# A change to a kernel

A Trainium2 kernel in raw Bass. Each change is traced through the code before it is run; then its result is given, and at the end why.

## The inputs

The reference program's inputs, by name, type and shape:

~~~text
x: float32 [32, 64, 128]
ctx_1024: float32 [32, 64, 128]
mask_1x1xSxS2_fk1: float32 [1, 1, 64, 64]
L0_attn_W_in: float32 [128, 2320]
L0_attn_conv_w: float32 [256, 4]
L0_attn_conv_b: float32 [256]
L0_attn_delta_param: float32 [16]
L0_attn_W_gate: float32 [128, 256]
L0_attn_norm_w: float32 [256]
L0_attn_W_out: float32 [256, 128]
L0_xattn_Wq: float32 [128, 128]
L0_xattn_bq: float32 [128]
L0_xattn_Wk: float32 [128, 128]
L0_xattn_bk: float32 [128]
L0_xattn_Wv: float32 [128, 128]
L0_xattn_bv: float32 [128]
L0_xattn_Wo: float32 [128, 128]
L0_xattn_bo: float32 [128]
L0_ffn_w_gate: float32 [16, 128]
L0_ffn_w1_e: float32 [16, 64, 128]
L0_ffn_w3_e: float32 [16, 64, 128]
L0_ffn_w2_e: float32 [16, 128, 64]
L0_ffn_w1_s: float32 [128, 128]
L0_ffn_w3_s: float32 [128, 128]
L0_ffn_w2_s: float32 [128, 128]
L1_attn_w_qkv: float32 [128, 384]
L1_attn_w_out: float32 [128, 128]
L1_attn_b_out: float32 [128]
L1_xattn_Wq: float32 [128, 128]
L1_xattn_Wkv: float32 [128, 256]
L1_xattn_Wout: float32 [128, 128]
L1_xattn_bout: float32 [128]
L1_ffn_proj_w: float32 [8, 128]
L1_ffn_proj_b: float32 [8]
L1_ffn_expert_bias: float32 [8]
L1_ffn_fc1_w: float32 [8, 256, 128]
L1_ffn_fc1_b: float32 [8, 256]
L1_ffn_fc2_w: float32 [8, 128, 256]
L1_ffn_fc2_b: float32 [8, 128]
L1_ffn_sh1_w: float32 [512, 128]
L1_ffn_sh1_b: float32 [512]
L1_ffn_sh2_w: float32 [128, 512]
L1_ffn_sh2_b: float32 [128]
~~~

## The kernel

This version passes the check below. Parts that the changes do not touch are left out, as marked.

~~~python
from contextlib import ExitStack
import concourse.bass as bass
from concourse import mybir
F32 = mybir.dt.float32
BF16 = mybir.dt.bfloat16
I32 = mybir.dt.int32
ALU = mybir.AluOpType
ACT = mybir.ActivationFunctionType
AX = mybir.AxisListType.X
P = 128
SEQ = 64
TOKENS = 2048
CHUNK = 512
NCH = TOKENS // CHUNK
TILES = CHUNK // P
# ... lines 16 to 19 left out
STAGES = 6
# ... lines 21 to 23 left out
def _program(nc, ctx, dram, out, where_c, where_w):
    def sb(name, shape, dt=F32):
        return ctx.enter_context(nc.sbuf_tensor("sb_" + name, shape, dt))
    def sem(name):
        return ctx.enter_context(nc.semaphore(name))
    bank = [ctx.enter_context(nc.psum_tensor(f"bank{k}", [P, 512], F32)) for k in range(8)]
    xT = sb("xT", [P, TOKENS])
    ctxT = sb("ctxT", [P, TOKENS])
    const_sb = sb("consts", [P, sum(n for _, n in where_c.values())])
    skip0 = where_w[0]["wcT"][0] + where_w[0]["wcT"][1]
    w_sb = [sb(f"w{n}", [P, sum(k for _, k in w.values()) - (0 if n else skip0)]) for n, w in enumerate(where_w)]
    def const(name):
        a, n = where_c[name]
        return const_sb[:, a:a + n]
    def w(stage, name):
        a, n = where_w[stage][name]
        a -= 0 if stage else skip0
        return w_sb[stage][:, a:a + n]
    ident, centre, mean = const("ident"), const("centre"), const("mean")
    xs = sb("xs", [P, CHUNK])
    resid = sb("resid", [P, CHUNK])
    sq = sb("sq", [P, CHUNK])
    lnv = sb("lnv", [P, CHUNK])
    rstd = sb("rstd", [P, CHUNK])
    s_x0 = sem("first_x_loaded")
    s_x_in = sem("other_x_loaded")
    s_w = [sem(f"weights{n}_loaded") for n in range(STAGES)]
# ... lines 51 to 53 left out
    s_resid = sem("resid_ready")
    s_cen = sem("centred")
    s_sq = sem("squares_ready")
    s_var = sem("variance_ready")
    s_lnv = sem("log_variance_ready")
    s_rstd = sem("rstd_ready")
    s_x = sem("x_ready")
    s_xs = sem("x_copied")
    def wait(eng, s, value):
        if isinstance(value, int) and value <= 0:
            return
        eng.wait_ge(s, value + 1 if any(s is one_ahead for one_ahead in (s_x, s_lnv, s_cen, s_t1, s_zt)) else value)
    def settled(eng):
        eng.wait_ge(s_const, 16)
    def cols(c):
        return xT[:, bass.ts(c, CHUNK)] if isinstance(c, int) else xT[:, bass.ds(c * CHUNK, CHUNK)]
# ... lines 70 to 72 left out
    def norm_pe_centre(pe, t):
        wait(pe, s_resid, t + 1)
        pe.matmul(bank[6][:], centre, resid[:], start=True, stop=True).then_inc(s_cen, 1)
# ... lines 76 to 84 stand in the diff
        wait(act, s_var, t + 1)
        act.activation(lnv[:], bank[7][:], ACT.Ln, bias=eps_ln[:]).then_inc(s_lnv, 1)
# ... lines 87 to 96 stand in the diff
        return None
    no_pre = no_tail
    def is_first(c):
        return isinstance(c, int) and c == 0
    def is_last(c):
        return isinstance(c, int) and c == NCH - 1
    def run(eng, fronts, pres, tails):
        hook = nothing
        for front, pre, tail in zip(fronts, pres, tails):
            front(0, hook, lambda piece: pre(1, piece))
            with eng.Fori(1, NCH - 1) as c:
                front(c, lambda part: tail(c - 1, part), lambda piece: pre(c + 1, piece))
            front(NCH - 1, lambda part: tail(NCH - 2, part), nothing)
# ... lines 110 to 115 stand in the diff
    s_eps = sem("eps_set")
    s_prep = sem("operands_prepared")
    arena = sb("arena", [P, 24624])
    def carve(start):
        at = [start]
        def take(n):
            at[0] += n
            assert at[0] <= 24624, at[0]
            return arena[:, at[0] - n:at[0]]
# ... lines 125 to 142 left out
    xa = take(2 * CHUNK).rearrange("p (m k n) -> p m k n", m=2, k=TILES)
    xbd = take(TILES * NH * 32).rearrange("p (k h b d) -> p k h b d", k=TILES, h=NH, b=2)
    gt = take(TILES * 4 * SEQ).rearrange("p (k j t) -> p k j t", k=TILES, j=4)
    yg = take(TILES * 4 * SEQ).rearrange("p (k j t) -> p k j t", k=TILES, j=4)
    ysq = take(TILES * 4 * SEQ).rearrange("p (k j t) -> p k j t", k=TILES, j=4)
# ... lines 148 to 157 left out
    rows_of = const("rows_of").rearrange("p (b n) -> p b n", b=2)
# ... lines 159 to 162 left out
    s_dtc = sem("dt_chain")
# ... lines 164 to 175 left out
    def seqs(ap, b):
        return ap.rearrange("p (k b t) -> p k b t", k=TILES, b=2)[:, :, b, :]
    spare = sb("spare", [P, 8])
    s_zt = sem("logits_stored")
    ysum2 = rms_r.rearrange("p (k j t) -> p k j t", k=TILES, j=2)
    ysum1 = rms_l[:, 0:TILES * SEQ].rearrange("p (k t) -> p k t", k=TILES)
# ... lines 182 to 192 left out
    qb, kb, bo1, mneg = sb("qb", [P, 4]), sb("kb", [P, 4]), sb("bo1", [P, 1]), sb("mneg", [P, SEQ])
    ones64 = const("ones64").rearrange("p (i r) -> p i r", i=2)
    s_p1, s_bv = sem("attn_operands"), sem("wo_bv")
# ... lines 196 to 236 left out
    head_spread = const("head_spread").rearrange("p (k n) -> p k n", k=4)
# ... lines 238 to 256 left out
    ones128 = const("ones128").rearrange("p (j r) -> p j r", j=4)
# ... lines 258 to 300 left out
    s2v, f2v = w(5, "s2").rearrange("p (m n) -> p m n", m=4), w(5, "f2").rearrange("p (i n) -> p i n", i=16)
# ... lines 302 to 307 left out
    def _(sync):
        for dst, name in ((wbT, "wbT"), (wcT, "wcT")):
            a, n = where_w[0][name]
            sync.dma_start(dst, dram["w0"][:, a:a + n].rearrange("p (h n) -> p h n", n=P)).then_inc(s_bc, 16)
        sync.dma_start(xT[:, 0:CHUNK], dram["x"][:, 0:CHUNK]).then_inc(s_x0, 16)
        sync.dma_start(w_sb[0][:], dram["w0"][:, skip0:]).then_inc(s_w[0], 16)
# ... lines 314 to 316 left out
        for n in range(1, STAGES):
            sync.dma_start(w_sb[n][:], dram[f"w{n}"]).then_inc(s_w[n], 16)
        for c in range(NCH):
            wait(sync, s_x, NCH * (STAGES - 1) + c + 1)
            sync.dma_start(out[:, bass.ts(c, CHUNK)], xT[:, bass.ts(c, CHUNK)]).then_inc(s_out, 16)
# ... lines 322 to 327 stand in the diff
            pool.wait_ge(s_dtc, 4)
            pool.wait_ge(s_const, 16)
        def front0(c, hook, nxt):
            if not is_first(c):
                hook(0)
            for k in range(TILES):
                wait(pool, s_l, 8 * c + 2 * k - 2)
                a = la[:, 4 * c + k, :] if isinstance(c, int) else la[:, bass.ds(4 * c + k, 1), :].rearrange("p a h -> p (a h)")
# ... lines 336 to 341 stand in the diff
                wait(pool, s_t1, c)
                pool.tensor_tensor(ysum2, ysq[:, :, 0:2, :], ysq[:, :, 2:4, :], ALU.add).then_inc(s_ys, 1)
                wait(pool, s_ys, 2 * c + 1)
                pool.tensor_tensor(ysum1, ysum2[:, :, 0, :], ysum2[:, :, 1, :], ALU.add).then_inc(s_ys, 1)
        def front1(c, hook, nxt):
            if is_first(c):
                hook(0)
                pool.wait_ge(s_y, TILES * NCH)
# ... lines 350 to 356 left out
        def pre3(c, piece):
            if piece == 4:
# ... lines 359 to 361 left out
                pool.tensor_tensor(win, win, winv3.unsqueeze(2).to_broadcast([P, 2, 4, P]), ALU.mult).then_inc(s_wn, 1)
# ... lines 363 to 393 left out
    def _(act):
# ... lines 395 to 401 left out
        def dt_steps():
            act.wait_ge(s_dtc, 2)
# ... lines 404 to 409 left out
        def front0(c, hook, nxt):
# ... lines 411 to 437 left out
            for q in range(2):
                wait(act, s_gp, 2 * c + q + 1)
                wait(act, s_yg, 2 * c)
                act.activation(gt[:, :, 2 * q:2 * q + 2, :].rearrange("p k j t -> p j k t"),
                               bank[2 + q][:].rearrange("p (j k t) -> p j k t", j=2, k=TILES), ACT.Tanh,
                               scale=0.5).then_inc(s_gt, 1)
            for m in range(2):
                wait(act, s_tr, 2 * c + m + 1)
                wait(act, s_y, 4 * c)
                for b in range(2):
                    r = slice(64 * b, 64 * b + 64)
                    act.activation(xbd[r, :, 8 * m:8 * m + 8, b, :],
                                   bank[4 + m][r, :].rearrange("p (k h d) -> p k h d", k=TILES, h=8), ACT.Copy,
# ... lines 451 to 455 left out
            for q in range(2):
                wait(act, s_yg, 2 * c + q + 1)
                wait(act, s_ss, c)
                act.activation(ysq[:, 2 * q:2 * q + 2], yg[:, 2 * q:2 * q + 2], ACT.Square).then_inc(s_ysq, 1)
        def tail0(c, part):
            if part == 0:
# ... lines 462 to 464 left out
                act.activation(rms_l, bank[6][:], ACT.Ln, scale=1.0 / 256, bias=eps_rms[:]).then_inc(s_rl, 1)
# ... lines 466 to 472 stand in the diff
            if piece == 0:
                wait(act, s_s, 8 * c)
                wait(act, s_kp, c + 1)
                for j in range(4):
                    act.activation(kx[:, :, j, :], bank[2][:].rearrange("p (b t) -> p b t", b=SEQS), ACT.Identity,
                                   scale=const("inner")[:, j:j + 1], bias=kb[:, j:j + 1]).then_inc(s_kx, 1)
            if piece == 1:
                wait(act, s_pv, 4 * c)
                for q, bk in enumerate((5, 0)):
                    wait(act, s_vp, 2 * c + q + 1)
                    for h2 in range(2):
                        for i in range(2):
                            r, o = slice(64 * h2, 64 * h2 + 64), 16 * i + 8 * h2
                            act.activation(vx[r, 4 * q:4 * q + 4, i, :, o:o + 8],
                                           bank[bk][r, :].rearrange("p (b g r) -> p b g r", b=4, g=4)[:, :, :, o:o + 8],
# ... lines 488 to 494 stand in the diff
                pre1(0, 1)
# ... lines 496 to 524 left out
        def tail1(c, part):
            if part == 1:
                norm_act_square(act, NCH + c)
# ... lines 528 to 563 left out
        def tail2(c, part):
            if part == 1:
                norm_act_square(act, 2 * NCH + c)
            if part == 2:
                norm_act_rstd(act, 2 * NCH + c)
        def pre3(c, piece):
            if piece == 0:
                for n, dst in enumerate((lq, lk[:, :, 2:2 + SEQ])):
# ... lines 572 to 574 left out
                    act.activation(dst, src, ACT.Copy, scale=128.0 ** -0.5 if n == 0 else 1.0).then_inc(s_c3, 1)
# ... lines 576 to 580 left out
            if piece == 2:
                for n, (a, b) in enumerate(((0, 4), (4, 6))):
# ... lines 583 to 620 left out
        def pre4(c, piece):
            if piece < 2:
# ... lines 623 to 625 left out
                for j in range(4):
                    act.activation(kx4[:, 4 * n:4 * n + 4, j, :], bank[n][:].rearrange("p (b t) -> p b t", b=4), ACT.Copy,
                                   scale=const("inner")[:, j:j + 1]).then_inc(s_kx4, 1)
# ... lines 629 to 665 left out
        def front5a(c, hook, nxt):
# ... lines 667 to 670 left out
            for n in range(4):
# ... lines 672 to 674 left out
                if is_first(c) and n == 0:
                    wait(act, s_zt, NCH)
# ... lines 677 to 699 left out
        def tail5(c, part):
            if part == 1:
                norm_act_square(act, 5 * NCH + c)
# ... lines 703 to 708 left out
    def _(dve):
        def setup_dve():
            dve.memset(eps_ln[:], LN_EPS).then_inc(s_eps, 1)
            dve.memset(eps_rms[:], RMS_EPS).then_inc(s_eps, 1)
            dve.memset(one[:], 1.0).then_inc(s_dtc, 1)
            for n, ahead in enumerate((s_x, s_lnv, s_cen, s_t1, s_zt)):
                dve.memset(spare[:, n:n + 1], 0.0).then_inc(ahead, 1)
            dve.wait_ge(s_const, 16)
            dve.wait_ge(s_w[0], 16)
            for dst, name in ((ident_bf, "ident"), (acausal_bf, "acausal"), (acausal128_bf, "acausal128"),
                              (sel16_bf, "sel16"), (sel8_bf, "sel8")):
                dve.tensor_copy(dst[:], const(name))
# ... lines 721 to 730 left out
            dve.tensor_tensor(dtz[:], dt, w(0, "delta").unsqueeze(1).to_broadcast([P, NH, NH]), ALU.add).then_inc(s_dtc, 1)
            dve.wait_ge(s_dte, 4)
            dve.scalar_tensor_tensor(out=dtz[:], in0=dtz[:], scalar=0.0, in1=dtl[:], op0=ALU.max, op1=ALU.add)\
               .then_inc(s_dtc, 1)
            dve.wait_ge(s_dtc, 3)
            dve.scalar_tensor_tensor(out=la[:], in0=la[:], scalar=-1.0, in1=dtz[:], op0=ALU.mult, op1=ALU.mult)\
               .then_inc(s_dtc, 1)
        def front0(c, hook, nxt):
            wait(dve, s_g, 8 * c)
            settled(dve)
            dve.tensor_copy(xs[:], cols(c)).then_inc(s_xs, 1)
# ... lines 742 to 771 left out
            for u in range(8):
# ... lines 773 to 776 left out
                dve.tensor_tensor(Ms[k % 2][:, 8 * half:8 * half + 8, :],
                                  bank[4 + half][:].rearrange("p (h t) -> p h t", h=8), Ls[half], ALU.mult)\
# ... lines 779 to 785 stand in the diff
                wait(dve, s_rms, c + 1)
                wait(dve, s_cen, c)
                dve.tensor_tensor(resid[:], bank[7][:], rms_r, ALU.mult).then_inc(s_t1, 1)
                wait(dve, s_t1, c + 1)
# ... lines 790 to 796 stand in the diff
                wait(dve, s_vp, 2 * c)
                settled(dve)
                dve.tensor_copy(cdup, ctx_c.rearrange("p (b t) -> p b t", b=SEQS).unsqueeze(2)
                                .to_broadcast([P, SEQS, 2, SEQ])).then_inc(s_cd, 1)
            if piece in (1, 2):
                wait(dve, s_s, 8 * c)
                wait(dve, s_qp, c + 1)
                for g in (0, 1) if piece == 1 else (2, 3):
                    dve.tensor_scalar(qg[:, g, :], bank[4][:], const("group")[:, g:g + 1], qb[:, g:g + 1], ALU.mult,
                                      ALU.add).then_inc(s_qg, 1)
        def front1(c, hook, nxt):
# ... lines 808 to 819 stand in the diff
                hook(0)
            def masked(u):
                wait(dve, s_s, 8 * c + u + 1)
                wait(dve, s_tp, 8 * c + u - 2)
                dve.tensor_tensor(prob[u % 3].rearrange("p (h t) -> p h t", h=8),
                                  bank[2 + u % 3][:].rearrange("p (h t) -> p h t", h=8),
                                  mneg[:].unsqueeze(1).to_broadcast([P, 8, SEQ]), ALU.add).then_inc(s_ms, 1)
            def maxima(u):
                wait(dve, s_ms, 8 * c + u + 1)
                dve.tensor_reduce(rowmax[u % 3][:], prob[u % 3].rearrange("p (h t) -> p h t", h=8), AX, ALU.max).then_inc(s_mx, 1)
            def less_max(u):
                wait(dve, s_mx, 8 * c + u + 1)
                s = prob[u % 3].rearrange("p (h t) -> p h t", h=8)
                dve.tensor_tensor(s, s, rowmax[u % 3][:].unsqueeze(2).to_broadcast([P, 8, SEQ]), ALU.subtract).then_inc(s_sb, 1)
# ... lines 834 to 854 left out
                    nxt(1)
        def tail1(c, part):
# ... lines 857 to 865 stand in the diff
        def routing(c):
            done = [0]
# ... lines 868 to 872 left out
            def b4(ap, n):
                return ap.unsqueeze(2).to_broadcast([P, ap.shape[1], n])
# ... lines 875 to 896 left out
            other = g4.unsqueeze(2).to_broadcast([P, 4, 4, 4])
            mine = g4.unsqueeze(3).to_broadcast([P, 4, 4, 4])
# ... lines 899 to 903 left out
            step(dve.tensor_tensor(gbv, gbv, const("below4").unsqueeze(1).to_broadcast([P, 4, 16]), ALU.mult))
# ... lines 905 to 909 left out
            step(dve.tensor_reduce(cnt[:], ga[:].rearrange("p k g o -> p (k g) o"), AX, ALU.add))
# ... lines 911 to 929 left out
            fourth = m8[:, :, 3:4].to_broadcast([P, 4, 16])
# ... lines 931 to 934 left out
            step(dve.tensor_reduce(ngt[:], gt2[:], AX, ALU.add))
# ... lines 936 to 960 left out
            step(dve.tensor_reduce(wsum[:], wsel[:], AX, ALU.add))
# ... lines 962 to 990 left out
        def pre2(c, piece):
            if piece == 0:
                wait(dve, s_x, NCH + c + 1)
                wait(dve, s_lg, c)
                settled(dve)
                dve.tensor_copy(xs[:], cols(c)).then_inc(s_xs, 1)
            if piece == 1:
                chain[0] = routing(c)
        def front2(c, hook, nxt):
            if is_first(c):
                dve.wait_ge(s_w[2], 16)
# ... lines 1002 to 1034 left out
            advance(R_OPS)
        def tail2(c, part):
# ... lines 1037 to 1043 stand in the diff
                norm_dve_scale(dve, t, c)
        def pre3(c, piece):
            if piece == 0:
# ... lines 1047 to 1049 left out
                for o in range(6):
                    k = lk[:, :, o:o + 63:2].unsqueeze(3).to_broadcast([P, SEQS, SEQ // 2, 2])
                    dve.tensor_tensor(qk[:, o].rearrange("p (b m i) -> p b m i", b=SEQS, i=2), q, k, ALU.mult)\
                       .then_inc(s_qk, 1)
            if piece == 1:
                wait(dve, s_hs_read, 2 * c + 2)
                for n, a in enumerate((2, 0)):
                    dve.tensor_reduce(wmax[:, n], sco[:, a:a + 4, :].rearrange("p o n -> p n o"), AX, ALU.max).then_inc(s_wm, 1)
            if piece == 2:
                wait(dve, s_sp, 6 * c)
                for n, a in enumerate((2, 0)):
                    wait(dve, s_wm, 2 * c + n + 1)
                    dve.tensor_tensor(win[:, n], sco[:, a:a + 4, :], wmax[:, n].unsqueeze(1).to_broadcast([P, 4, P]),
                                      ALU.subtract).then_inc(s_wx, 1)
            if piece == 3:
                for n in range(2):
                    wait(dve, s_we, 2 * c + n + 1)
                    dve.tensor_reduce(wden[:, n], win[:, n].rearrange("p o n -> p n o"), AX, ALU.add).then_inc(s_ws, 1)
        def front3(c, hook, nxt):
# ... lines 1069 to 1077 left out
            for n in range(6):
# ... lines 1079 to 1083 left out
                v = lv[:, :, o:o + 63:2].unsqueeze(3).to_broadcast([P, SEQS, SEQ // 2, 2])
# ... lines 1085 to 1093 left out
                hook(1)
        def tail3(c, part):
# ... lines 1096 to 1104 stand in the diff
                norm_dve_scale(dve, t, c)
        def pre4(c, piece):
            if piece == 0:
                ctx_c = ctxT[:, bass.ts(c, CHUNK)] if isinstance(c, int) else ctxT[:, bass.ds(c * CHUNK, CHUNK)]
                wait(dve, s_v4, 2 * c)
                wait(dve, s_x, 3 * NCH + c + 1)
                for i, src in enumerate((ctx_c, cols(c))):
                    settled(dve)
                    dve.tensor_copy(xcat[:, :, i, :], src.rearrange("p (b t) -> p b t", b=SEQS)).then_inc(s_xc, 1)
            else:
                wait(dve, s_q4, c + 1)
                wait(dve, s_s4, 16 * c)
                for g in range(4):
                    dve.tensor_scalar(qg4[:, g, :], bank[5][:], const("group")[:, g:g + 1], None, ALU.mult).then_inc(s_qg4, 1)
        def front4(c, hook, nxt):
# ... lines 1120 to 1123 left out
            def maxima(u):
                wait(dve, s_s4, 16 * c + u + 1)
                wait(dve, s_sb4, 16 * c + u - 1)
                dve.tensor_reduce(rowmax4[u % 2][:], bank[(5, 0, 1)[u % 3]][:].rearrange("p (j t) -> p j t", j=4), AX,
                                  ALU.max).then_inc(s_mx4, 1)
            def less_max(u):
                wait(dve, s_mx4, 16 * c + u + 1)
                wait(dve, s_tp4, 16 * c + u - 3)
                dve.tensor_tensor(prob4[u % 4].rearrange("p (j t) -> p j t", j=4),
                                  bank[(5, 0, 1)[u % 3]][:].rearrange("p (j t) -> p j t", j=4),
                                  rowmax4[u % 2][:].unsqueeze(2).to_broadcast([P, 4, P]), ALU.subtract).then_inc(s_sb4, 1)
# ... lines 1135 to 1156 left out
                    nxt(1)
        def tail4(c, part):
# ... lines 1159 to 1171 stand in the diff
                z = zt[:, TILES * c:TILES * (c + 1), :] if isinstance(c, int) else zt[:, bass.ds(c * TILES, TILES), :]
                dve.tensor_tensor(z, bank[6][:, 0:TILES * 8].rearrange("p (k e) -> p k e", e=8),
                                  w(5, "br").unsqueeze(1).to_broadcast([P, TILES, 8]), ALU.add).then_inc(s_zt, 1)
        def prepare5():
# ... lines 1176 to 1181 left out
            for dst, src in ((ones_bf, "ones"), (earlier_bf, "earlier")):
                step(dve.tensor_copy(dst, const(src)), more=True)
            for t in (eq5, ra5, rb5, cumA, cumB):
                step(dve.memset(t, 0.0), more=True)
# ... lines 1186 to 1191 stand in the diff
            step(dve.tensor_tensor(b2r[0:24, :], b2r[0:24, :], b2p[0:24, 1, :], ALU.subtract))
            step(dve.tensor_copy(b2p[0:24, 2, :], b2r[0:24, :]), more=True)
            assert n[0] == PREP_OPS
        def weights5():
# ... lines 1196 to 1201 left out
            def by(ap):
                return ap.unsqueeze(2).to_broadcast([P, 16, E5])
# ... lines 1204 to 1207 left out
            step(dve.tensor_tensor(sg5, sg5, w(5, "be").unsqueeze(1).to_broadcast([P, 16, E5]), ALU.add))
            step(dve.tensor_scalar(sg5, sg5, 1e-12, None, ALU.max))
            step(dve.tensor_reduce(tm5, sg5, AX, ALU.max))
            step(dve.reciprocal(ti5, tm5))
            step(dve.tensor_tensor(sg5, sg5, by(ti5), ALU.mult))
            step(dve.tensor_reduce(tm5, sg5, AX, ALU.add))
# ... lines 1214 to 1217 left out
            second = m85[:, :, 1:2].to_broadcast([P, 16, E5])
            step(dve.tensor_tensor(tmp5, sg5, second, ALU.is_gt), more=True)
            step(dve.tensor_tensor(eq5[:, :, 4:], sg5, second, ALU.is_equal))
            step(dve.tensor_reduce(tm5, tmp5, AX, ALU.add), more=True)
# ... lines 1222 to 1229 left out
            step(dve.tensor_reduce(tm5, wt5, AX, ALU.add))
# ... lines 1231 to 1233 left out
        def search(it):
            done = SEARCH_OPS * it + 1
            by_e = cand.bitcast(F32).unsqueeze(1).to_broadcast([P, 16, E5])
# ... lines 1237 to 1240 left out
            with nc.allow_low_precision("counts up to 16"):
                dve.tensor_reduce(npart, ge5.rearrange("p k e -> p e k"), AX, ALU.add).then_inc(s_part, 1)
# ... lines 1243 to 1252 left out
        def front5a(c, hook, nxt):
# ... lines 1254 to 1261 left out
            else:
                for n in range(8):
# ... lines 1264 to 1270 stand in the diff
            def step(ins, more=False):
                ins.then_inc(s_se, 1)
# ... lines 1273 to 1275 left out
            thrb = thr.bitcast(F32).unsqueeze(1).to_broadcast([P, 16, E5])
# ... lines 1277 to 1279 left out
            with nc.allow_low_precision("counts up to 16"):
                dve.tensor_reduce(npart, tmp5.rearrange("p k e -> p e k"), AX, ALU.add).then_inc(s_rk, 1)
# ... lines 1282 to 1292 left out
            step(dve.tensor_tensor(kw5, bank[5][:, P:2 * P].rearrange("p (k e) -> p k e", e=E5),
                                   room.unsqueeze(1).to_broadcast([P, 16, E5]), ALU.is_lt))
# ... lines 1295 to 1321 left out
                    hook(1)
        def tail5(c, part):
# ... lines 1324 to 1330 stand in the diff
            if part == 1:
                norm_dve_scale(dve, t, c)
# ... lines 1333 to 1336 left out
    def _(pe):
# ... lines 1338 to 1346 left out
        def dt_products():
            pe.wait_ge(s_x_in, 16)
            pe.wait_ge(s_w[0], 16)
# ... lines 1350 to 1353 left out
        def front0(c, hook, nxt):
            for h in range(NH):
# ... lines 1356 to 1363 left out
                pe.matmul(bank[h % 2][:], KT[:, h, :], cols(c), start=True, stop=True).then_inc(s_v, 1)
# ... lines 1365 to 1370 left out
                if h == 5:
                    wait(pe, s_L, 8 * c)
                    for m in range(2):
                        pe.matmul(bank[2 + m][:], w0v["w_x"][:, m, :], cols(c), start=True, stop=True).then_inc(s_xp, 1)
# ... lines 1375 to 1378 left out
            for j in range(4):
                for b in range(2):
                    mm = pe.matmul(bank[2 + j // 2][:, (j % 2) * 256:(j % 2) * 256 + 256], w0v["w_gate"][:, b, j, :],
                                   seqs(cols(c), b), start=(b == 0), stop=(b == 1))
                if j % 2:
                    mm.then_inc(s_gp, 1)
            for m in range(2):
                wait(pe, s_si, 2 * c + m + 1)
                wait(pe, s_m, 8 * c)
                for k in range(TILES):
                    mm = pe.transpose(bank[4 + m][:, k * P:(k + 1) * P], xa[:, m, k, :], ident)
                mm.then_inc(s_tr, 1)
            def l_g(k):
                wait(pe, s_R, 4 * c + k + 1)
                for half in range(2):
# ... lines 1394 to 1398 left out
                    pe.matmul(bank[2 + half][:].rearrange("p (h t) -> p h t", h=8), ident_bf[:],
                              acausal_bf[:].unsqueeze(1).to_broadcast([P, 8, SEQ]), start=True, stop=False)
                    pe.matmul(bank[2 + half][:], const("later"),
                              decay[k % 2][:, 8 * half:8 * half + 8, :].rearrange("p h t -> p (h t)"),
                              start=False, stop=True).then_inc(s_l, 1)
                for half in range(2):
                    u = 2 * k + half
                    if k == 0:
                        wait(pe, s_xbd, 4 * c + 4)
                        wait(pe, s_vev, 16 * c + 16)
                        wait(pe, s_xs, c + 1)
                    else:
                        wait(pe, s_m, 8 * c + u - 1)
                    for b in range(2):
                        q = (2 * k + b) * SEQ
                        mm = pe.matmul(bank[4 + half][64 * b:64 * b + 64, :].rearrange("p (h t) -> p h t", h=8),
                                       xs[:, q:q + SEQ], V[:, 8 * half:8 * half + 8, q:q + SEQ], start=True, stop=True)
# ... lines 1416 to 1425 left out
                mm.then_inc(s_y, 1)
            for k in range(TILES):
# ... lines 1428 to 1434 stand in the diff
                wait(pe, s_x, c)
                for b in range(2):
# ... lines 1437 to 1442 stand in the diff
                                       start=(j == 0), stop=(j == 3))
                mm.then_inc(s_po, 1)
            if part == 1:
                norm_pe_centre(pe, c)
            if part == 2:
                norm_pe_var(pe, c)
        def pre1(c, piece):
            if piece == 0:
                ctx_c = ctxT[:, bass.ts(c, CHUNK)] if isinstance(c, int) else ctxT[:, bass.ds(c * CHUNK, CHUNK)]
                wait(pe, s_ms, 8 * c - 2)
                wait(pe, s_x, c + 1)
                pe.matmul(bank[4][:], w(1, "wq"), cols(c), start=True, stop=True).then_inc(s_qp, 1)
                wait(pe, s_ms, 8 * c - 1)
                pe.matmul(bank[2][:], w(1, "wk"), ctx_c, start=True, stop=True).then_inc(s_kp, 1)
            if piece == 1:
                wait(pe, s_cd, c + 1)
                for q, bk in enumerate((5, 0)):
# ... lines 1460 to 1464 left out
        def front1(c, hook, nxt):
            if is_first(c):
                pe.wait_ge(s_yg, 2 * NCH)
# ... lines 1468 to 1476 stand in the diff
            def scores(u):
# ... lines 1478 to 1529 left out
        def tail1(c, part):
            t = NCH + c
            if part == 0:
# ... lines 1533 to 1541 stand in the diff
            if piece == 0:
                wait(pe, s_xs, NCH + c + 1)
                wait(pe, s_ct, c)
                for k in range(TILES):
                    mm = pe.matmul(bank[4][:, 16 * k:16 * k + 16], xs[:, k * P:(k + 1) * P], w(2, "wr"), start=True, stop=True)
                mm.then_inc(s_lg, 1)
            if piece == 1:
# ... lines 1549 to 1551 left out
                for k in range(TILES):
# ... lines 1553 to 1555 left out
        def front2(c, hook, nxt):
            if is_first(c):
                pe.wait_ge(s_pt, 8 * NCH)
                pe.wait_ge(s_o, TILES * NCH)
                pe.wait_ge(s_w[2], 16)
# ... lines 1561 to 1563 left out
            for n in range(9 + 2):
                if n < 9:
# ... lines 1566 to 1571 left out
                    pe.matmul(bank[n % 2][:], w1v[:, i, :], cols(c), start=True, stop=True).then_inc(s_g2, 1)
# ... lines 1573 to 1576 left out
                    pe.matmul(bank[2 + n % 2][:], w3v[:, i, :], cols(c), start=True, stop=True).then_inc(s_u2, 1)
# ... lines 1578 to 1583 left out
                if n >= 2:
                    if n == 2:
                        wait(pe, s_resid, 2 * NCH + c)
# ... lines 1587 to 1604 left out
                if n == 3 and not is_first(c):
                    hook(2)
# ... lines 1607 to 1615 stand in the diff
        def pre3(c, piece):
            if piece == 0:
                wait(pe, s_hs_read, 2 * c)
                wait(pe, s_x, 2 * NCH + c + 1)
                for n in range(3):
                    if n == 2:
                        wait(pe, s_c3, 3 * c)
                    pe.matmul(bank[2 + n][:], w(3, "wqkv")[:, n * P:(n + 1) * P], cols(c), start=True, stop=True).then_inc(s_q3, 1)
            if piece == 1:
                for o in range(6):
# ... lines 1626 to 1628 left out
                    for k in range(TILES):
                        mm = pe.matmul(bank[2 + o // 4][32 * k:32 * k + 32, (o % 4) * P:(o % 4 + 1) * P], const("head_sum"),
# ... lines 1631 to 1633 left out
        def front3(c, hook, nxt):
            if is_first(c):
# ... lines 1636 to 1638 left out
                pe.wait_ge(s_w[3], 16)
                pre3(0, 0)
                hook(0)
                pe.wait_ge(s_resid, 3 * NCH)
# ... lines 1643 to 1648 left out
            for n, o in enumerate((0, 1, 4, 5, 2, 3)):
# ... lines 1650 to 1658 left out
                for k in range(TILES):
# ... lines 1660 to 1667 left out
        def tail3(c, part):
            t = 3 * NCH + c
            if part == 0:
                wait(pe, s_lnv, t)
                pe.matmul(bank[7][:], ident, cols(c), start=True, stop=False)
                for n in range(3):
# ... lines 1674 to 1682 stand in the diff
            if piece == 0:
                wait(pe, s_xc, 2 * c + 2)
# ... lines 1685 to 1689 left out
                pe.matmul(bank[5][:], w(4, "wq"), cols(c), start=True, stop=True).then_inc(s_q4, 1)
# ... lines 1691 to 1697 left out
        def front4(c, hook, nxt):
            if is_first(c):
# ... lines 1700 to 1703 left out
                pe.wait_ge(s_w[4], 16)
                pre4(0, 0)
                pre4(0, 1)
            def scores(u):
# ... lines 1708 to 1716 left out
                for half in range(2):
                    if half:
                        pe.matmul(scored[:, :, SEQ:], ident_bf[:],
                                  acausal128_bf[:, SEQ:].unsqueeze(1).to_broadcast([P, 4, SEQ]), start=True, stop=False)
# ... lines 1721 to 1766 left out
        def tail4(c, part):
            t = 4 * NCH + c
            if part == 0:
# ... lines 1770 to 1784 stand in the diff
        def count(it):
            wait(pe, s_part, it + 1)
            pe.matmul(bank[5][:, 0:E5], ones_bf, npart, start=True, stop=True).then_inc(s_cnt, 1)
        def front5a(c, hook, nxt):
            if is_first(c):
# ... lines 1790 to 1793 left out
                pe.wait_ge(s_w[5], 16)
            for n in range(8):
                if n < 4:
                    wait(pe, s_sge, 4 * c + n - 3)
                    pe.matmul(bank[n][:], s1v[:, n, :], cols(c), start=True, stop=True).then_inc(s_sf1, 1)
# ... lines 1799 to 1807 left out
        def front5b(c, hook, nxt):
            def up(i):
# ... lines 1810 to 1814 left out
                pe.matmul(bank[bk][:], f1v[:, i, :], cols(c), start=True, stop=True).then_inc(s_f1, 1)
# ... lines 1816 to 1821 left out
            if is_first(c):
# ... lines 1823 to 1836 left out
                wait(pe, s_zt, NCH)
# ... lines 1838 to 1843 left out
            wait(pe, s_resid, 5 * NCH + c)
# ... lines 1845 to 1857 left out
            for n in range(3):
                mm = pe.matmul(bank[3][:], b2p[0:24, n, :], combc[0:24, :], start=False, stop=(n == 2))
# ... lines 1860 to 1868 stand in the diff
        setup_pe()
        run(pe, [front0, front1, front2, front3, front4, front5a, front5b],
            [no_pre, pre1, pre2, pre3, pre4, no_pre, no_pre], [tail0, tail1, tail2, tail3, tail4, no_tail, tail5])
def _layouts(np, a):
    B, S, D = a["x"].shape
    T = B * S
# ... lines 1875 to 1891 left out
    wo = a["L0_attn_W_out"].reshape(4, 4, hd, D)
# ... lines 1893 to 1895 left out
    for b in range(2):
        wgp[:, b, :, :, b, :] = wg
        wop[:, b, :, b] = wo.transpose(1, 2, 0, 3)
# ... lines 1899 to 1904 left out
    w2 = dict(wq=a["L0_xattn_Wq"].T, wk=a["L0_xattn_Wk"].T, wv=a["L0_xattn_Wv"].T, wo=a["L0_xattn_Wo"].T,
              bq=col(a["L0_xattn_bq"]), bk=col(a["L0_xattn_bk"]), bv=col(a["L0_xattn_bv"]), bo=col(a["L0_xattn_bo"]),
# ... lines 1907 to 1910 left out
    w3 = dict(wr=a["L0_ffn_w_gate"].T, w1=up(a["L0_ffn_w1_e"], a["L0_ffn_w1_s"]), w3=up(a["L0_ffn_w3_e"], a["L0_ffn_w3_s"]),
              w2=np.concatenate([w2e, a["L0_ffn_w2_s"].T], 1))
    w4 = dict(wqkv=a["L1_attn_w_qkv"], wo=a["L1_attn_w_out"], bo=col(a["L1_attn_b_out"]))
    w5 = dict(wq=a["L1_xattn_Wq"], wk=a["L1_xattn_Wkv"][:, :128], wv=a["L1_xattn_Wkv"][:, 128:], wo=a["L1_xattn_Wout"],
              bo=col(a["L1_xattn_bout"]))
    w6 = dict(wr=a["L1_ffn_proj_w"].T, br=rows(a["L1_ffn_proj_b"]), be=rows(a["L1_ffn_expert_bias"]),
              f1=a["L1_ffn_fc1_w"].reshape(8 * 256, 128).T, b1=a["L1_ffn_fc1_b"].reshape(16, 128).T,
              f2=a["L1_ffn_fc2_w"].transpose(0, 2, 1).reshape(16, 128, 128).transpose(1, 0, 2).reshape(128, -1),
              b2=pad128(np.concatenate([a["L1_ffn_fc2_b"]] * 3, 0)),
              s1=a["L1_ffn_sh1_w"].T, sb1=a["L1_ffn_sh1_b"].reshape(4, 128).T,
              s2=a["L1_ffn_sh2_w"].T.reshape(4, 128, 128).transpose(1, 0, 2).reshape(128, -1), sb2=col(a["L1_ffn_sh2_b"]))
    return {"x": a["x"].reshape(T, D).T, "ctx": a["ctx_1024"].reshape(T, D).T}, [w1, w2, w3, w4, w5, w6]
def _constants(np):
# ... lines 1924 to 1929 left out
    out["centre"] = np.eye(128) - 1.0 / 128
# ... lines 1931 to 1951 left out
    for part in range(3):
        for e in range(16):
            sel[16 * part + e, e // 2, 64 * (e % 2):64 * (e % 2) + 64] = 1
    out["sel16"] = sel
    sel = np.zeros((128, 8, 128))
    for part in range(3):
# ... lines 1958 to 1974 left out
def _pack(np, parts):
    at, where = 0, {}
# ... lines 1977 to 1999 left out
~~~

## The check

Each version is built for the chip and then run in the instruction-level simulator with its race detector on. The run must end, and the outputs must be finite and agree with the reference within bounds. A version can fail by a data race, a semaphore race, a deadlock, NaN or inf, wrong values, a read of memory that it has not written, or a refusal by the build. The simulator fills memory that was never written with NaN and refuses most reads of bytes that still belong to an earlier tile. The race detector takes semaphore waits and drains, with what follows from them, as order. Queue order serves between TensorE's matmuls and transposes, except in the row-tile case below; on another engine it does not order a compute instruction's write after an earlier compute instruction's read, whatever the distance. It also counts as data races, when nothing orders them, two engines on one PSUM bank and 32-partition quadrant, reads included; two matmuls from different row tiles of one tiling mode into one bank and quadrant; and two Pool instructions in which different Q7 cores both read or both write the same 16 partitions, the cores being counted from each operand's start partition. A wait on an engine's compute instruction covers its earlier compute instructions. Most reads of SBUF or PSUM bytes last written under another tensor's name are refused, padding included.

## Change 1, to the kernel above

~~~diff
--- before.py
+++ after.py
@@ -76,9 +76,13 @@
     def norm_pe_var(pe, t):
         wait(pe, s_sq, t + 1)
         pe.matmul(bank[7][:], mean, sq[:], start=True, stop=True).then_inc(s_var, 1)
-    def norm_act_square(act, t):
-        wait(act, s_cen, t + 1)
-        act.activation(sq[:], bank[6][:], ACT.Square).then_inc(s_sq, 1)
+    def norm_act_square(act, t, centred=None):
+        if centred is None:
+            wait(act, s_resid, t + 1)
+            act.activation(sq[:], resid[:], ACT.Square).then_inc(s_sq, 1)
+        else:
+            wait(act, s_cen, t + 1)
+            act.activation(sq[:], centred, ACT.Square).then_inc(s_sq, 1)
     def norm_act_rstd(act, t, load=True):
         if load:
             load_set(act, EXP_LN_SET)
@@ -87,10 +91,10 @@
         wait(act, s_lnv, t + 1)
         wait(act, s_x, t)
         act.activation(rstd[:], lnv[:], ACT.Exp, scale=-0.5).then_inc(s_rstd, 1)
-    def norm_dve_scale(dve, t, c):
+    def norm_dve_scale(dve, t, c, centred=None):
         wait(dve, s_rstd, t + 1)
         settled(dve)
-        dve.tensor_tensor(cols(c), bank[6][:], rstd[:], ALU.mult).then_inc(s_x, 1)
+        dve.tensor_tensor(cols(c), resid[:] if centred is None else centred, rstd[:], ALU.mult).then_inc(s_x, 1)
     def nothing(part):
         return None
     def no_tail(c, part):
@@ -110,6 +114,19 @@
             hook = lambda part, tail=tail: tail(NCH - 1, part)
         for part in range(3):
             hook(part)
+    after_prep = const("sel16")
+    bcol, bcen, wmean = after_prep[:, 0:4], after_prep[:, 4:8], after_prep[:, 8:41]
+    s_bcol, s_bcen, s_bcp, s_fold = (sem("bias_columns"), sem("bias_columns_centred"), sem("bias_columns_copied"),
+                                     sem("weights_centred"))
+    s_wsum = sem("weight_rows_summed")
+    to_centre = [(1, "wo", 0, 1), (2, "w2", 0, 9), (3, "wo", 0, 1), (4, "wo", 0, 1), (5, "s2", 0, 4), (5, "f2", 0, 8),
+                 (5, "f2", 8, 8), (5, "b2", 0, 1)]
+    FOLD = 2 * len(to_centre)
+    def fold_tiles(stage, name, first, many):
+        return w(stage, name).rearrange("p (i n) -> p i n", n=P)[:, first:first + many, :]
+    def fold_mean(n):
+        at = sum(t[3] for t in to_centre[:n])
+        return wmean[:, at:at + to_centre[n][3]]
     eps_ln = sb("eps_ln", [P, 1])
     eps_rms = sb("eps_rms", [P, 1])
     one = sb("one", [P, 1])
@@ -322,6 +339,13 @@
         sync.wait_ge(s_out, 16 * NCH)
     @block.gpsimd
     def _(pool):
+        def centre_weights():
+            for n, (stage, name, first, many) in enumerate(to_centre):
+                pool.wait_ge(s_wsum, n + 1)
+                v, m = fold_tiles(stage, name, first, many), fold_mean(n)
+                pool.tensor_scalar(m, m, -1.0 / 128, None, ALU.mult).then_inc(s_fold, 1)
+                pool.wait_ge(s_fold, 2 * n + 1)
+                pool.tensor_tensor(v, v, m.unsqueeze(2).to_broadcast([P, many, P]), ALU.add).then_inc(s_fold, 1)
         def setup_pool():
             pool.memset(xbd, 0.0).then_inc(s_zero, 1)
             pool.memset(xcv, 0.0).then_inc(s_zero, 1)
@@ -336,6 +360,8 @@
                 settled(pool)
                 pool.tensor_tensor(decay[k % 2], a.unsqueeze(2).to_broadcast([P, NH, SEQ]),
                                    const("upto").unsqueeze(1).to_broadcast([P, NH, SEQ]), ALU.mult).then_inc(s_R, 1)
+            if is_first(c):
+                centre_weights()
         def tail0(c, part):
             if part == 0:
                 wait(pool, s_ysq, 2 * c + 2)
@@ -466,7 +492,7 @@
                 wait(act, s_rl, c + 1)
                 act.activation(rms_r, rms_l, ACT.Exp, scale=-0.5).then_inc(s_rms, 1)
             if part == 1:
-                norm_act_square(act, c)
+                norm_act_square(act, c, bank[6][:])
             if part == 2:
                 norm_act_rstd(act, c, load=False)
         def pre1(c, piece):
@@ -488,7 +514,7 @@
                                            ACT.Copy).then_inc(s_vx, 1)
         def front1(c, hook, nxt):
             if is_first(c):
-                act.wait_ge(s_p1, 4)
+                act.wait_ge(s_p1, 3)
                 act.wait_ge(s_y, TILES * NCH)
                 act.wait_ge(s_z1, 1)
                 pre1(0, 0)
@@ -779,7 +805,20 @@
                    .then_inc(s_m, 1)
                 if u == 6:
                     gated(0)
+                if is_first(c):
+                    stage, name, first, many = to_centre[u]
+                    dve.wait_ge(s_w[stage], 16)
+                    dve.tensor_reduce(fold_mean(u), fold_tiles(stage, name, first, many), AX, ALU.add).then_inc(s_wsum, 1)
+            if is_first(c):
+                dve.wait_ge(s_bv, 1)
+                dve.wait_ge(s_w[5], 16)
+                dve.tensor_tensor(bcol[:, 0:1], bank[7][:, 0:1], w(1, "bo"), ALU.add).then_inc(s_bcol, 1)
+                for n, b in enumerate((w(3, "bo"), w(4, "bo"), w(5, "sb2"))):
+                    dve.tensor_copy(bcol[:, n + 1:n + 2], b).then_inc(s_bcol, 1)
             gated(1)
+            if is_first(c):
+                dve.wait_ge(s_bcen, 1)
+                dve.tensor_copy(bcen, bank[7][:, 4:8]).then_inc(s_bcp, 1)
         def tail0(c, part):
             if part == 0:
                 wait(dve, s_po, c + 1)
@@ -790,7 +829,7 @@
                 settled(dve)
                 dve.tensor_tensor(resid[:], resid[:], cols(c), ALU.add).then_inc(s_resid, 1)
             if part == 1:
-                norm_dve_scale(dve, c, c)
+                norm_dve_scale(dve, c, c, bank[6][:])
         def pre1(c, piece):
             if piece == 0:
                 ctx_c = ctxT[:, bass.ts(c, CHUNK)] if isinstance(c, int) else ctxT[:, bass.ds(c * CHUNK, CHUNK)]
@@ -808,12 +847,11 @@
             if is_first(c):
                 dve.wait_ge(s_w[1], 16)
                 dve.wait_ge(s_ctx, 16)
-                dve.wait_ge(s_bv, 1)
-                dve.tensor_tensor(bo1[:], bank[0][:, 0:1], w(1, "bo"), ALU.add).then_inc(s_p1, 1)
+                dve.wait_ge(s_bcp, 1)
                 dve.tensor_tensor(qb[:], const("group"), w(1, "bq").to_broadcast([P, 4]), ALU.mult).then_inc(s_p1, 1)
                 dve.tensor_tensor(kb[:], const("inner"), w(1, "bk").to_broadcast([P, 4]), ALU.mult).then_inc(s_p1, 1)
                 dve.tensor_scalar(mneg[:], w(1, "mask"), -1000000000.0, None, ALU.mult).then_inc(s_p1, 1)
-                dve.wait_ge(s_p1, 4)
+                dve.wait_ge(s_p1, 3)
                 dve.wait_ge(s_y, TILES * NCH)
                 for piece in range(3):
                     pre1(0, piece)
@@ -857,9 +895,8 @@
             t = NCH + c
             if part == 0:
                 wait(dve, s_po1, c + 1)
-                wait(dve, s_cen, t)
                 settled(dve)
-                dve.scalar_tensor_tensor(out=resid[:], in0=bank[7][:], scalar=bo1[:], in1=cols(c), op0=ALU.add,
+                dve.scalar_tensor_tensor(out=resid[:], in0=bank[7][:], scalar=bcen[:, 0:1], in1=cols(c), op0=ALU.add,
                                          op1=ALU.add).then_inc(s_resid, 1)
             if part == 1:
                 norm_dve_scale(dve, t, c)
@@ -1037,7 +1074,6 @@
             t = 2 * NCH + c
             if part == 0:
                 wait(dve, s_w2, 9 * c + 9)
-                wait(dve, s_cen, t)
                 settled(dve)
                 dve.tensor_tensor(resid[:], bank[5][:], cols(c), ALU.add).then_inc(s_resid, 1)
             if part == 1:
@@ -1096,9 +1132,8 @@
             t = 3 * NCH + c
             if part == 0:
                 wait(dve, s_po3, c + 1)
-                wait(dve, s_cen, t)
                 dve.scalar_tensor_tensor(out=resid[:].rearrange("p (k n) -> p k n", k=TILES),
-                                         in0=const("windows").unsqueeze(1).to_broadcast([P, TILES, P]), scalar=w(3, "bo"),
+                                         in0=const("windows").unsqueeze(1).to_broadcast([P, TILES, P]), scalar=bcen[:, 1:2],
                                          in1=bank[7][:].rearrange("p (k n) -> p k n", k=TILES), op0=ALU.mult, op1=ALU.add)\
                    .then_inc(s_resid, 1)
             if part == 1:
@@ -1159,13 +1194,12 @@
             t = 4 * NCH + c
             if part == 0:
                 wait(dve, s_po4, c + 1)
-                wait(dve, s_cen, t)
                 settled(dve)
-                dve.scalar_tensor_tensor(out=resid[:], in0=bank[7][:], scalar=w(4, "bo"), in1=cols(c), op0=ALU.add,
+                dve.scalar_tensor_tensor(out=resid[:], in0=bank[7][:], scalar=bcen[:, 2:3], in1=cols(c), op0=ALU.add,
                                          op1=ALU.add).then_inc(s_resid, 1)
             if part == 1:
                 norm_dve_scale(dve, t, c)
-                dve.tensor_tensor(xs[:], bank[6][:], rstd[:], ALU.mult).then_inc(s_xs, 1)
+                dve.tensor_tensor(xs[:], resid[:], rstd[:], ALU.mult).then_inc(s_xs, 1)
             if part == 3:
                 dve.wait_ge(s_w[5], 16)
                 wait(dve, s_lg5, c + 1)
@@ -1186,6 +1220,7 @@
             step(dve.memset(bitf, float(1 << 29)), more=True)
             step(dve.memset(thr, 0), more=True)
             dve.memset(cand, 1 << 29).then_inc(s_se, 1)
+            dve.wait_ge(s_fold, FOLD)
             step(dve.tensor_copy(b2p[0:24, 0, :], w(5, "b2")[0:24, :]))
             step(dve.tensor_tensor(b2r[0:24, :], w(5, "b2")[0:24, :], b2p[0:24, 0, :], ALU.subtract))
             step(dve.tensor_copy(b2p[0:24, 1, :], b2r[0:24, :]))
@@ -1264,7 +1299,7 @@
                     search(8 * (c - 1) + n)
             wait(dve, s_sf2, 4 * c + 4)
             dst = shared_x[:, bass.ts(c, CHUNK)] if isinstance(c, int) else shared_x[:, bass.ds(c * CHUNK, CHUNK)]
-            dve.scalar_tensor_tensor(out=dst, in0=bank[4][:], scalar=w(5, "sb2"), in1=cols(c), op0=ALU.add,
+            dve.scalar_tensor_tensor(out=dst, in0=bank[4][:], scalar=bcen[:, 3:4], in1=cols(c), op0=ALU.add,
                                      op1=ALU.add).then_inc(s_shx, 1)
         def kept5():
             base, n = SEARCH_OPS * BITS + 1, [0]
@@ -1324,7 +1359,6 @@
             t = 5 * NCH + c
             if part == 0:
                 wait(dve, s_f2, 17 * c + 17)
-                wait(dve, s_cen, t)
                 settled(dve)
                 src = shared_x[:, bass.ts(c, CHUNK)] if isinstance(c, int) else shared_x[:, bass.ds(c * CHUNK, CHUNK)]
                 dve.tensor_tensor(resid[:], bank[3][:], src, ALU.add).then_inc(s_resid, 1)
@@ -1428,7 +1462,14 @@
                 l_g(k)
                 if k:
                     y(k - 1)
+            if is_first(c):
+                pe.wait_ge(s_w[1], 16)
+                pe.wait_ge(s_dtc, 4)
+                pe.matmul(bank[7][:, 0:1], w(1, "wo"), w(1, "bv"), start=True, stop=True).then_inc(s_bv, 1)
             y(TILES - 1)
+            if is_first(c):
+                pe.wait_ge(s_bcol, 4)
+                pe.matmul(bank[7][:, 4:8], centre, bcol, start=True, stop=True).then_inc(s_bcen, 1)
         def tail0(c, part):
             if part == 0:
                 wait(pe, s_ys, 2 * c + 2)
@@ -1437,6 +1478,7 @@
                     mm = pe.matmul(seqs(bank[6][:], b), rows_of[:, b, :], ysum1, start=True, stop=True)
                 mm.then_inc(s_ss, 1)
                 wait(pe, s_lnv, c)
+                wait(pe, s_bcp, 1)
                 for b in range(2):
                     for j in range(4):
                         mm = pe.matmul(seqs(bank[7][:], b), w0v["w_out"][:, b, j, :], yg[:, :, j, :],
@@ -1468,9 +1510,8 @@
                 pe.wait_ge(s_L, 8 * NCH)
                 pe.wait_ge(s_m, 8 * NCH)
                 pe.wait_ge(s_w[1], 16)
-                pe.matmul(bank[0][:, 0:1], w(1, "wo"), w(1, "bv"), start=True, stop=True).then_inc(s_bv, 1)
+                pe.wait_ge(s_fold, FOLD)
                 pe.wait_ge(s_ctx, 16)
-                pe.wait_ge(s_p1, 1)
                 pre1(0, 0)
                 pre1(0, 1)
                 hook(0)
@@ -1533,9 +1574,6 @@
                 wait(pe, s_o, 4 * c + 4)
                 wait(pe, s_lnv, t)
                 pe.matmul(bank[7][:], w(1, "wo"), attn, start=True, stop=True).then_inc(s_po1, 1)
-            if part == 1:
-                wait(pe, s_x, t)
-                norm_pe_centre(pe, t)
             if part == 2:
                 norm_pe_var(pe, t)
         def pre2(c, piece):
@@ -1607,9 +1645,6 @@
             nxt(1)
         def tail2(c, part):
             t = 2 * NCH + c
-            if part == 1:
-                wait(pe, s_x, t)
-                norm_pe_centre(pe, t)
             if part == 2:
                 wait(pe, s_lnv, t)
                 norm_pe_var(pe, t)
@@ -1674,9 +1709,6 @@
                     wait(pe, s_wvs, 3 * c + n + 1)
                     mm = pe.matmul(bank[7][:], w(3, "wo"), wvs[:, n, :], start=False, stop=(n == 2))
                 mm.then_inc(s_po3, 1)
-            if part == 1:
-                wait(pe, s_x, t)
-                norm_pe_centre(pe, t)
             if part == 2:
                 norm_pe_var(pe, t)
         def pre4(c, piece):
@@ -1770,15 +1802,12 @@
                 wait(pe, s_o4, 4 * c + 4)
                 wait(pe, s_lnv, t)
                 pe.matmul(bank[7][:], w(4, "wo"), attn4, start=True, stop=True).then_inc(s_po4, 1)
-            if part == 1:
-                wait(pe, s_x, t)
-                wait(pe, s_zt, c)
-                norm_pe_centre(pe, t)
             if part == 2:
                 norm_pe_var(pe, t)
             if part == 3:
                 pe.wait_ge(s_w[5], 16)
                 wait(pe, s_xs, 2 * NCH + c + 1)
+                wait(pe, s_zt, c)
                 for k in range(TILES):
                     mm = pe.matmul(bank[6][:, 8 * k:8 * k + 8], xs[:, k * P:(k + 1) * P], w(5, "wr"), start=True, stop=True)
                 mm.then_inc(s_lg5, 1)
@@ -1860,9 +1889,6 @@
             mm.then_inc(s_f2, 1)
         def tail5(c, part):
             t = 5 * NCH + c
-            if part == 1:
-                wait(pe, s_x, t)
-                norm_pe_centre(pe, t)
             if part == 2:
                 wait(pe, s_lnv, t)
                 norm_pe_var(pe, t)
~~~

### Trace

1. The hunks, in order.
- `norm_act_square` and `norm_dve_scale` take `resid` unless given a centred operand. Semaphores s_resid and s_cen.
- New names: `bcol`, `bcen`, `wmean` inside `const("sel16")`; semaphores s_bcol, s_bcen, s_bcp, s_fold, s_wsum; the list `to_centre`.
- Pool: `centre_weights`, called at the end of `front0(0)`.
- Activation: tail0 passes bank 6; the s_p1 wait goes from 4 to 3.
- Vector: eight reductions in the `u` loop of `front0(0)`, bias columns through bank 7, bo1 removed, s_cen waits removed, biases from `bcen`, an s_fold wait in `prepare5`.
- TensorE: the `wo`/`bv` product moves from front1, bank 0, to front0, bank 7. A centring product of the biases is added. An s_fold wait enters front1. `norm_pe_centre` goes from tails 1 to 5, and the s_zt wait moves to part 3.

2. Sizes. The widths in `to_centre` sum to 1+9+1+1+4+8+8+1 = 33, and `wmean` is columns 8:41, 33 wide. sel16 holds 8 x 128 columns, so it fits. There are eight entries for u = 0..7, and FOLD = 16 matches two Pool increments per entry. These counts close.

3. Is sel16 still being read when `wmean` is first written? `setup_dve` reads it in `dve.tensor_copy(dst[:], const(name))` on the same engine, where queue order does not serve for a write after a read. Later `dve.wait_ge(s_dtc, 3)` waits on a later Vector instruction, and that covers the copy. The constant's DMA is covered by `dve.wait_ge(s_const, 16)`. Whether other engines read `const("sel16")` stands in left-out lines.

4. The arithmetic of the fold. A matmul computes `lhsT.T @ rhs`, so the columns of the stationary `wo` are output channels. Subtracting the row mean over 128 free columns therefore removes the mean over output channels. `m * (-1/128)` then `v + m` does that. The residual stream after stage 0 is a centred value times a per-token factor, so its channel mean is zero. The biases are centred with `centre`. In `f2`, `s2`, `w2` and `b2` each 128-column block is one set of output channels, so the values agree.

5. Pool side. For n = 0: `pool.wait_ge(s_wsum, 1)`, `m` scaled, s_fold = 1, `pool.wait_ge(s_fold, 1)`, then `v` written with s_fold = 2. For n = 7: s_wsum 8, then s_fold 15 and 16. Each Vector reduction reads v and writes m before its s_wsum increment, so Pool's rewrites follow them. All operands are SBUF and fp32, legal for Pool. The next entry uses other columns.

6. Who else reads the weights being rewritten? In front1 TensorE has `pe.wait_ge(s_fold, FOLD)` before its later uses. `prepare5` has the same wait before reading `b2`. There is one earlier reader, the moved product in front0(0):
`pe.matmul(bank[7][:, 0:1], w(1, "wo"), w(1, "bv"), start=True, stop=True).then_inc(s_bv, 1)`.
Pool's entry n = 0 is `(1, "wo", 0, 1)`, which rewrites those same 128 columns of `w_sb[1]` on all partitions. Is the read ordered with that write?

7. Read before write? Pool would need a wait that follows s_bv. Its `front0(0)` issues four decay products with waits on s_l up to 8·0 + 2·3 − 2 = 4. Then come only s_wsum and s_fold waits. s_wsum = 1 comes from the Vector reduction at u = 0. The Vector engine's `dve.wait_ge(s_bv, 1)` stands after the whole u loop, so even s_wsum = 8 does not imply s_bv. The s_l value of 4 is reached after the `l_g(1)` products, long before the moved matmul. Nothing orders the read first.

8. Write before read? The TensorE waits ahead of the matmul are s_w[1] and s_dtc ≥ 4, plus those of `l_g(3)` and `y(2)`. `l_g(3)` waits on s_R = 4, the fourth decay product, which Pool issues before `centre_weights`. A wait on it covers only Pool's earlier instructions. The s_m waits bring in Vector multiplies and perhaps reductions, which are reads of `wo` and not Pool's writes. s_fold is awaited by TensorE only in front1. Some lines of `y` are left out, but s_fold is new here, the diff adds no wait on it in `y`, and no other semaphore is incremented by or after `centre_weights` before tail0. Nothing orders the write first.

9. So Pool's `pool.tensor_tensor(v, v, m..., ALU.add)` on `w(1, "wo")` and TensorE's stationary read of it are unordered. The product would be centred afterwards, so either old or new weights give the same final `bcen`, but that is harmless only to values. The overlap of accesses remains a data race.

10. The bank 7 chain. The s_bv product writes column 0, Vector reads it and raises s_bcol. TensorE waits for 4 before writing columns 4:8, and Vector waits s_bcen before reading. tail0 has `wait(pe, s_bcp, 1)` before its products on bank 7, and s_bcp is not in the one-ahead list. Does it deadlock? s_bv needs l_g(3) and y(2), whose multiplies precede Vector's wait. s_bcen needs y(3), whose multiplies are also issued already, and `gated(1)` is not awaited by it in printed lines. The printed lines show no cycle. Whether `y` uses bank 7 is left out.

11. Removed s_cen waits. At t = 4 the rewrite of `resid` must follow the TensorE centre read of t = 3. Vector's scale at t = 3 waited on s_rstd 4, which goes through s_lnv, s_var, s_sq and s_cen. That closes it. From t = 4 on, the square's read of `resid` is covered by the same s_rstd chain. Is Vector's own read in `norm_dve_scale` covered before the next part 0? In stage 1 the s_po1 wait follows attention work fed by later Vector instructions, which cover it. The remaining `wait(dve, s_cen, c)` in tail0 needs at most 4 with the one-ahead, reached by tail0's own four products plus the setup increment.

12. s_p1 now counts qb, kb and mneg, so 3 is right. bo1 has no printed reader left. The s_zt wait now sits in part 3, before the only tail4 write of bank 6.

13. Ranking. The fault on `w(1, "wo")` comes in the first chunk of stage 0, before any output, and exists on every schedule, since neither engine waits for the other. No earlier fault follows from the printed lines. The expected result is a data race between Pool's centring write and TensorE's weight read.

Verdict before the run: it fails with a data race (chance of passing: 5 in 100).

### Result

The version failed with a data race.

~~~text
RaceCondition: Single-core race (core 0)
READ(sb_w1) without proper synchronization with prior op WRITE(sb_w1) which is Pool instruction #13, but this READ is only synchronized with Pool instructions through #11.
Prior Instruction I-92 :  PL TensorTensor wait:S[weights_centred]>=1 out=[dt.float32@sb_w1_set+384:[[580, 128], [1, 128]]] in=[dt.float32@sb_w1_set+384:[[580, 128], [1, 128]], dt.float32@sb_consts_set+1232:[[4472, 128], [1, 1], [0, 128]]] op=AluOpType.add  update:S[weights_centred]++1
Current Instruction I-4908 :  PE Matmult wait:S[dt_chain]>=4 out=[dt.float32@bank7_set:[[512, 128], [1, 1]]] in=[dt.float32@sb_w1_set+514:[[580, 128], [1, 1]], dt.float32@sb_w1_set+384:[[580, 128], [1, 128]]] start_tensor_calc=True stop_tensor_calc=True tile_size=(128, 128) tile_position=(0, 0)  update:S[wo_bv]++1
~~~

## Trying a fix

Steps 6 to 9 found this fault: I-92 is Pool's add on `wo` in sb_w1, instruction #13, and I-4908 is the moved `wo_bv` product, ordered only through #11. The repair makes Pool wait for s_bv, so the original weights are read first.

~~~diff
--- before.py
+++ after.py
@@ -341,4 +341,5 @@
     def _(pool):
         def centre_weights():
+            pool.wait_ge(s_bv, 1)
             for n, (stage, name, first, many) in enumerate(to_centre):
                 pool.wait_ge(s_wsum, n + 1)
~~~

s_bv rises when the TensorE product has completed, so Pool's writes to `wo` now follow its read. Of Pool's work the product needs only what is issued before `centre_weights`, such as the four decay products, and no printed wait on s_fold stands before front1 on TensorE, so no cycle appears. What remains is a second fault hidden by the first: bank 7 in the left-out lines of `y`, another reader of sel16, or Vector's own reads of `resid` in later stages. Chance of passing: 77 in 100.

The patched version failed with a data race.

~~~text
RaceCondition: Single-core race (core 0)
WRITE(sb_resid) without proper synchronization with prior op READ(sb_resid) which is DVE instruction #583, but this WRITE is only synchronized with DVE instructions through #582.
Prior Instruction I-3274 : DVE TensorTensor out=[dt.float32@sb_xT_set:R[DVE_tmp_3281][[2048, 128], [1, 512]]] in=[dt.float32@sb_resid_set:[[512, 128], [1, 512]], dt.float32@sb_rstd_set:[[512, 128], [1, 512]]] op=AluOpType.mult  update:S[x_ready]++1
[cut]
~~~

### A second try, on top of the first

The run shows that the `wo` race is gone and that another fault, hidden by it, now shows. Vector instruction #583, I-3274, is the multiply in `norm_dve_scale`; since change 1 it reads `resid` in place of bank 6. A later Vector write of `resid` is ordered only through #582, one instruction short. The message is cut before the writer, so its stage is not shown. Removing `wait(dve, s_cen, t)` from tails 1 to 5 was sound for the TensorE read that vanished, but nothing replaced it for the new Vector read; step 11 took other waits to cover that. Each tail must wait for its predecessor's s_x, which is value t with the one-ahead. In `tail4` the multiply into `xs` reads `resid` after that increment, so s_xs is awaited too.

~~~diff
--- before.py
+++ after.py
@@ -897,4 +897,5 @@
             if part == 0:
                 wait(dve, s_po1, c + 1)
+                wait(dve, s_x, t)
                 settled(dve)
                 dve.scalar_tensor_tensor(out=resid[:], in0=bank[7][:], scalar=bcen[:, 0:1], in1=cols(c), op0=ALU.add,
@@ -1076,4 +1077,5 @@
             if part == 0:
                 wait(dve, s_w2, 9 * c + 9)
+                wait(dve, s_x, t)
                 settled(dve)
                 dve.tensor_tensor(resid[:], bank[5][:], cols(c), ALU.add).then_inc(s_resid, 1)
@@ -1134,4 +1136,5 @@
             if part == 0:
                 wait(dve, s_po3, c + 1)
+                wait(dve, s_x, t)
                 dve.scalar_tensor_tensor(out=resid[:].rearrange("p (k n) -> p k n", k=TILES),
                                          in0=const("windows").unsqueeze(1).to_broadcast([P, TILES, P]), scalar=bcen[:, 1:2],
@@ -1196,4 +1199,6 @@
             if part == 0:
                 wait(dve, s_po4, c + 1)
+                wait(dve, s_x, t)
+                wait(dve, s_xs, 2 * NCH + c)
                 settled(dve)
                 dve.scalar_tensor_tensor(out=resid[:], in0=bank[7][:], scalar=bcen[:, 2:3], in1=cols(c), op0=ALU.add,
@@ -1361,4 +1366,5 @@
             if part == 0:
                 wait(dve, s_f2, 17 * c + 17)
+                wait(dve, s_x, t)
                 settled(dve)
                 src = shared_x[:, bass.ts(c, CHUNK)] if isinstance(c, int) else shared_x[:, bass.ds(c * CHUNK, CHUNK)]
~~~

With the setup increment, s_x at t + 1 means that t scales have completed, so the scale of t − 1 has read `resid` before the next write. For s_xs, 2 · NCH copies plus c multiplies give 2 · NCH + c. Both counts rise from earlier Vector instructions, so neither wait can deadlock. The residual risk is a further race exposed where the removed centring products once ordered left-out accesses, or a value bound missed. Chance of passing: 80 in 100.

The patched version passed the check.

The patched version passed; it was not run on a chip. The two patches together cure both faults, but no run tested the second's six waits one by one. "Each tail must wait" is more than the message shows: it does not name the stage. In tail4, `s_lg5` already follows the `xs` product if part 3 comes before the next part 0, so for c above 0 both waits there may only repeat order that already holds. By the first patch Pool starts none of its eight rewrites before the moved product is done, though only the first of them touches the `wo` that it reads.

## Why change 1 failed

The check's text decides both faults: order between engines comes from semaphore waits and drains, with what follows from them, and outside TensorE queue order does not order a compute instruction's write after an earlier compute instruction's read on one engine.

Before the change nothing rewrote `wo`, so the load's wait was enough. The scale read bank 6, so the wait on `s_cen` protected the centring product's read of `resid`; the Vector read of `resid` in the scale is new, and that wait would not have covered it, since `s_cen` rises before the scale of the same t.

The Trainium skill's architecture page calls unsynced concurrent access to the same memory a real hazard. A row of `wo` read partly rewritten would give a wrong bias, so the result on a chip could be wrong (not run).

The trace in hindsight. Steps 7 and 8 decided the first fault. The counts 33, 16 and the `s_l` value 4 recount correctly. The result settles the doubt in step 8 about the left-out lines of `y`.

Step 9's "either old or new weights give the same final `bcen`" holds for rows wholly old or wholly new, but not for a row read half rewritten, so "harmless only to values" is too generous.

Step 11 missed the second fault. For Vector's own read of `resid` it tests stage 1 alone, and it leaves out tail4's second Vector read, the product into `xs`. The second run shows that at least one write of `resid` lacked this order, but not in which stage. The closing count of step 11 has one product too many: at c = 3 the value 4 is the setup increment and three products, because the fourth product comes after the writes that follow this wait. With the waits in tails 1 to 5 the patched version passed; no run shows which of them were needed. Steps 3, 8 and 10 also rest partly on left-out lines.

To carry over. When a change makes one engine rewrite loaded weights in place, list every reader of those columns, including reads the same change moves earlier, and see that waits or drains, or what follows from them, place each wholly before the rewrite or wholly after it. When it makes an engine other than TensorE read a buffer that the same engine later rewrites, find a wait or a drain, or what follows from one, that covers that read before the rewrite; a wait that protected another engine's earlier read need not cover it.
